# A change to a kernel

A Trainium2 kernel in Tile for eight cores. Each change is traced through the code before it is run; then its result is given, and at the end why.

## The inputs

From the reference program:

~~~python
kernel_name = 'mk_seq_preln_d1_jaxref_r8_0cb931'
~~~

The reference program's inputs, by name, type and shape, before any split over the cores:

~~~text
L0_attn_x: bfloat16 [4, 512, 128]
L0_attn_W_B: bfloat16 [128, 128]
L0_attn_b_B: bfloat16 [128]
L0_attn_W_C: bfloat16 [128, 128]
L0_attn_b_C: bfloat16 [128]
L0_attn_W_dt1: bfloat16 [128, 32]
L0_attn_b_dt1: bfloat16 [32]
L0_attn_W_dt2: bfloat16 [32, 128]
L0_attn_b_dt2: bfloat16 [128]
L0_attn_omega_base: bfloat16 [128]
L0_attn_D: bfloat16 [128]
L0_attn_W_out: bfloat16 [128, 128]
L0_attn_b_out: bfloat16 [128]
L0_ffn_Wr: bfloat16 [8, 128]
L0_ffn_W1: bfloat16 [8, 512, 128]
L0_ffn_W2: bfloat16 [8, 128, 512]
L0_ffn_W3: bfloat16 [8, 512, 128]
~~~

## The kernel

This version passes the check below.

~~~python
import math
import concourse.bass as bass
from concourse import mybir
from concourse.libnrt import PhysicalAddress, get_dma_mask_from_physical, logical_to_physical_core_id
ACT = mybir.ActivationFunctionType
ALU = mybir.AluOpType
AX = mybir.AxisListType
ET = mybir.EngineType
F32 = mybir.dt.float32
BF = mybir.dt.bfloat16
FH = mybir.dt.float16
I32 = mybir.dt.int32
GROUPS = [list(range(8))]
RANKS = ("core_a", "core_b", "hbm")
MAGIC = 12582912.0
NE = 8
CAP = 72
NS = 7 * CAP
def input_shard_spec():
    return {
        "L0_attn_x": (("core_a", "core_b"), None, None),
        "L0_ffn_W1": (RANKS, None, None),
        "L0_ffn_W2": (RANKS, None, None),
        "L0_ffn_W3": (RANKS, None, None),
    }
def kernel(tc, ins, outs):
    nc = tc.nc
    out = outs[0]
    P = 128
    def row(name):
        return ins[name][:].rearrange("(o n) -> o n", o=1)
    with tc.tile_pool(name="c", bufs=1) as cp, tc.tile_pool(name="w", bufs=4) as wp, \
            tc.tile_pool(name="ps", bufs=2, space=bass.MemoryType.PSUM) as pp, \
            tc.tile_pool(name="p1", bufs=1, space=bass.MemoryType.PSUM) as p1, \
            tc.manual_schedule(engines={ET.PE, ET.DVE, ET.Activation, ET.Pool, ET.SP}):
        def ps(tag, dt=F32):
            t = pp.tile([P, 512], F32, name="ps_" + tag, tag=tag)
            return t if dt == F32 else t[:].bitcast(dt)
        mm = nc.tensor.matmul
        def add(o, l, r):
            mm(o, l, r, start=False, stop=True, skip_group_check=True)
        def load(t, src):
            nc.sync.dma_start(out=t, in_=src)
        def col(name):
            return ins[name][:].rearrange("(n o) -> n o", o=1)
        xt = cp.tile([P, 2, 2, P], BF, name="xt")
        load(xt[:], ins["L0_attn_x"][0].rearrange("(c p t) d -> p c t d", c=2, p=P))
        wd1 = cp.tile([P, 32], BF, name="wd1")
        load(wd1[:], ins["L0_attn_W_dt1"][:, :])
        wz = cp.tile([P, 2, P], BF, name="wz")
        nc.vector.memset(wz[:], 0.0)
        bz = cp.tile([P, 1], BF, name="bz")
        nc.vector.memset(bz[:], 0.0)
        nc.vector.memset(bz[32:33, :], 1.0)
        load(wz[0:32, 0], ins["L0_attn_W_dt2"][:, :])
        load(bz[0:32, :], col("L0_attn_b_dt1"))
        load(wz[32:33, 0], row("L0_attn_b_dt2"))
        load(wz[32:33, 1], row("L0_attn_b_B"))
        w13 = cp.tile([P, 2, 4, P], BF, name="w13")
        load(w13[:, 0], ins["L0_ffn_W1"][0].rearrange("(p b) d -> p b d", p=P))
        wb = cp.tile([P, P], BF, name="wb")
        load(wb[:], ins["L0_attn_W_B"][:, :])
        rows = cp.tile([1, 3, P], BF, name="rows")
        load(rows[:, 0], row("L0_attn_omega_base"))
        load(w13[:, 1], ins["L0_ffn_W3"][0].rearrange("(p b) d -> p b d", p=P))
        wr = cp.tile([NE, P], BF, name="wr")
        load(wr[:], ins["L0_ffn_Wr"][:, :])
        dcol = cp.tile([P, 2], BF, name="dcol")
        load(dcol[:, 0:1], col("L0_attn_D"))
        wo = cp.tile([P, P], BF, name="wo")
        load(wo[:], ins["L0_attn_W_out"][:, :])
        wc = cp.tile([P, P], BF, name="wc")
        load(wc[:], ins["L0_attn_W_C"][:, :])
        load(rows[:, 1], row("L0_attn_b_C"))
        w2n = cp.tile([P, 512], BF, name="w2n")
        load(w2n[:], ins["L0_ffn_W2"][0])
        load(rows[:, 2], row("L0_attn_b_out"))
        load(dcol[:, 1:2], col("L0_attn_b_out"))
        scr = cp.tile([P, 2], F32, name="scr")
        hpi = cp.tile([P, 1], F32, name="hpi")
        nc.vector.memset(hpi[:], math.pi / 2)
        ncap = cp.tile([1, 1], F32, name="ncap")
        nc.vector.memset(ncap[:], -float(CAP))
        nc.scalar.activation(out=scr[:, 0:1], in_=hpi[:], func=ACT.Softplus)
        nhalf = cp.tile([P, 2], F32, name="nhalf")
        nc.vector.memset(nhalf[:], -0.5)
        zer = cp.tile([1, 512], BF, name="zer")
        nc.vector.memset(zer[:], 0.0)
        win = cp.tile([P, 2, P], FH, name="win")
        zero = cp.tile([P, 512], FH, name="zero")
        nc.vector.memset(zero[:], 0.0)
        onb = cp.tile([P, 256], BF, name="onb")
        nc.gpsimd.memset(onb[:], 1.0)
        onh = cp.tile([P, P], FH, name="onh")
        def diag(name, dt, one, n=P):
            t = cp.tile([P, P], dt, name=name)
            nc.gpsimd.affine_select(out=t[0:n, 0:n], in_=one[0:n, 0:n], pattern=[[-1, n]], base=0, channel_multiplier=1,
                                    compare_op=ALU.is_equal, fill=0.0)
            return t
        idb = diag("idb", BF, onb)
        nc.gpsimd.memset(onh[:], 1.0)
        idh = diag("idh", FH, onh)
        def ramp(j, base):
            nc.gpsimd.affine_select(out=win[:, j], in_=onh[:], pattern=[[1, P]], base=base, channel_multiplier=-1,
                                    compare_op=ALU.is_ge, fill=0.0)
        strict, tri = win[:, 0], win[:, 1]
        ramp(0, -1)
        ramp(1, 0)
        def rsqrt(v, name):
            ve = cp.tile([P, 2], F32, name=name + "e")
            nc.vector.tensor_scalar(out=ve[:], in0=v, scalar1=1e-5, scalar2=None, op0=ALU.add)
            y = cp.tile([P, 2], F32, name=name)
            nc.gpsimd.tensor_tensor(out=y[:], in0=ve[:], in1=nhalf[:], op=ALU.pow)
            return y
        idle = p1.tile([P, 512], F32, name="idle")
        def busy(n, w=128, first=False, at=None):
            for _ in range(n):
                mm((idle if at is None else at)[:, 256:256 + w], onb[:, 0:P], onb[:, 0:1].to_broadcast([P, w]), start=first, stop=True, skip_group_check=True)
        busy(1, 256, True)
        pid = nc.partition_id(engines=[ET.DVE, ET.PE])
        half = pid % 2
        def own(a, j):
            return a[:, j].rearrange("p t f -> p (t f)")[:, bass.ds(half * P, P)]
        w13T = cp.tile([P, 2, 512], BF, name="w13T")
        w2T = cp.tile([P, 512], BF, name="w2T")
        wall13 = cp.tile([P, NE, 2, 512], BF, name="wall13")
        wall2 = cp.tile([P, NE, 512], BF, name="wall2")
        def wtrans(j):
            pt = ps("t", BF) if j != 1 else p1.tile([P, 512], F32, name="w3t", tag="m")[:].bitcast(BF)
            for b in range(4):
                src = w13[:, j, b] if j < 2 else w2n[:].rearrange("d (f b) -> d b f", b=4)[:, b]
                nc.tensor.transpose(pt[:, b * P:(b + 1) * P], src, idb[:])
            return pt[:, 0:512]
        busy(4, 256)
        busy(1)
        pv = ps("h", BF)
        nc.tensor.transpose(pv[0:32, 0:P], wd1[:], idb[:])
        wd1T = cp.tile([32, P], BF, name="wd1T")
        nc.scalar.copy(out=wd1T[:], in_=pv[0:32, 0:P])
        busy(2, 256)
        pw = ps("h")
        mm(pw[:, 0:P], wd1T[:], wz[0:32, 0], start=True, stop=True)
        w12 = cp.tile([P, P], FH, name="w12")
        nc.scalar.copy(out=w12[:], in_=pw[:, 0:P])
        busy(2, 256)
        busy(1)
        mv = cp.tile([P, 4, 2], F32, name="mv")
        xn = cp.tile([P, 2, 2, P], FH, name="xn")
        xnT = cp.tile([P, 2, 2, P], FH, name="xnT")
        st = cp.tile([P, 4, 6], F32, name="st")
        rstd = []
        for c in range(2):
            for k in (2 * c, 2 * c + 1):
                nc.vector.bn_stats(out=st[:, k], in_=xt[:, c, k % 2])
            for k in (2 * c, 2 * c + 1):
                nc.vector.bn_aggr(out=mv[:, k], in_=st[:, k])
            rstd.append(rsqrt(mv[:, 2 * c:2 * c + 2, 1], f"r{c}"))
        cc_ = tc.collective(replica_groups=GROUPS, shared_outs=[wall13[:], wall2[:]], sems=3)
        cc = cc_.__enter__()
        sw = cc.sems
        iot = cp.tile([P, NS], FH, name="iot")
        nc.gpsimd.iota(iot[:], pattern=[[1, NS]], base=1, channel_multiplier=0, allow_small_or_imprecise_dtypes=True)
        sid = cp.tile([P, 7], F32, name="sid")
        nc.gpsimd.iota(sid[:], pattern=[[-CAP, 7]], base=6 * CAP + 1, channel_multiplier=1, allow_small_or_imprecise_dtypes=True)
        brow = cp.tile([1, 7], FH, name="brow")
        nc.gpsimd.iota(brow[:], pattern=[[-CAP, 7]], base=6 * CAP + 1, channel_multiplier=0, allow_small_or_imprecise_dtypes=True)
        zbs = []
        pts = []
        for c in range(2):
            zb = ps("z")
            zbs.append(zb)
            mm(zb[:].rearrange("p (k t s) -> p k t s", k=2, t=2), bz[:].to_broadcast([P, P]),
               wz[:].unsqueeze(2).to_broadcast([P, 2, 2, P]), start=True, stop=True)
            if c:
                pom = ps("h")
                mm(pom[:, 0:P], onb[0:1, 0:P], rows[:, 0], start=True, stop=True)
            pt = ps("t", FH)
            for t in range(2):
                k = 2 * c + t
                nc.vector.tensor_scalar(out=xn[:, c, t], in0=xt[:, c, t], scalar1=mv[:, k, 0:1], scalar2=rstd[c][:, t:t + 1],
                                        op0=ALU.subtract, op1=ALU.mult)
                nc.tensor.transpose(pt[:, t * P:(t + 1) * P], xn[:, c, t], idh[:])
            nc.scalar.copy(out=xnT[:, c].rearrange("p t f -> p (t f)"), in_=pt[:, 0:256])
        omc = cp.tile([P, P], FH, name="omc")
        nc.vector.tensor_scalar(out=omc[:], in0=pom[:, 0:P], scalar1=1.0 / (2 * math.pi), scalar2=None, op0=ALU.mult)
        wst = cp.tile([NE, 6], F32, name="wst")
        nc.vector.bn_stats(out=wst[:], in_=wr[:])
        wmv = cp.tile([NE, 2], F32, name="wmv")
        nc.vector.bn_aggr(out=wmv[:], in_=wst[:])
        wrc = cp.tile([NE, P], FH, name="wrc")
        nc.vector.tensor_scalar(out=wrc[:], in0=wr[:], scalar1=wmv[:, 0:1], scalar2=None, op0=ALU.subtract)
        cs = cp.tile([P, 2, 2, 2, P], FH, name="cs")
        prd = cp.tile([P, 2, 2, 2, P], FH, name="prd")
        dw = cp.tile([P, 2, 2, P], FH, name="dw")
        con = cp.tile([P, 2, 2, P], FH, name="con")
        dt = cp.tile([P, 2, 2, P], FH, name="dt")
        kk = cp.tile([P, 2, 256], F32, name="kk")
        rr = cp.tile([P, 2, 2, P], F32, name="rr")
        ra = cp.tile([P, 2, 2, P], F32, name="ra")
        for c in range(2):
            zb = zbs[c]
            for t in range(2):
                add(zb[:, t * P:(t + 1) * P], xnT[:, c, t], w12[:])
            for t in range(2):
                add(zb[:, (2 + t) * P:(3 + t) * P], xnT[:, c, t], wb[:])
            nc.scalar.activation(out=dt[:, c].rearrange("p t s -> p (t s)"), in_=zb[:, 0:256], func=ACT.Softplus)
            if c == 0:
                nc.vector.tensor_copy(out=w13T[:, 0], in_=wtrans(0))
        pt3 = wtrans(1)
        nc.scalar.activation(out=scr[:, 1:2], in_=dt[:, 1, 0, 0:1], func=ACT.Silu)
        diagD = cp.tile([P, P], BF, name="diagD")
        nc.gpsimd.tensor_tensor(out=diagD[:], in0=idb[:], in1=dcol[:, 0:1].to_broadcast([P, P]), op=ALU.mult)
        xnTf = xnT[:].rearrange("p c t f -> p (c t f)")
        xtf = xt[:].rearrange("p c t f -> p (c t f)")
        phs = []
        def phase(c):
            ph = ps("h")
            phs.append(ph)
            phv = ph[:, 0:256].rearrange("p (t s) -> p t s", t=2)
            if c:
                for t in range(2):
                    mm(phv, onh[:], dw[:, 0, t].unsqueeze(1).to_broadcast([P, 2, P]), start=t == 0, stop=True, skip_group_check=True)
            mm(phv, tri, dw[:, c, 0].unsqueeze(1).to_broadcast([P, 2, P]), start=c == 0, stop=True, skip_group_check=True)
            add(ph[:, 0:P], strict, dw[:, c, 1])
            add(ph[:, P:256], tri, dw[:, c, 1])
        def content(c, eng):
            eng.tensor_tensor(out=con[:, c].rearrange("p t s -> p (t s)"), in0=zbs[c][:, 256:512], in1=xn[:, c].rearrange("p t s -> p (t s)"), op=ALU.mult)
        def rnd(c):
            nc.vector.tensor_scalar(out=kk[:, c], in0=phs[c][:, 0:256], scalar1=MAGIC, scalar2=MAGIC, op0=ALU.add, op1=ALU.subtract)
        def rem(c):
            nc.vector.tensor_tensor(out=rr[:, c].rearrange("p t s -> p (t s)"), in0=phs[c][:, 0:256], in1=kk[:, c], op=ALU.subtract)
        def mag(c):
            nc.vector.tensor_scalar(out=ra[:, c].bitcast(I32), in0=rr[:, c].bitcast(I32), scalar1=0x7FFFFFFF, scalar2=None, op0=ALU.bitwise_and)
        for c in range(2):
            nc.vector.tensor_tensor(out=dw[:, c], in0=dt[:, c], in1=omc[:].unsqueeze(1).to_broadcast([P, 2, P]), op=ALU.mult)
            phase(c)
            if c == 0:
                content(0, nc.vector)
        pp1 = ps("t", BF)
        nc.tensor.transpose(pp1[:, 0:P], wo[:], idb[:])
        for j in range(2):
            nc.tensor.transpose(pp1[:, (j + 1) * P:(j + 2) * P], own(xt, j), idb[:])
        pcT = ps("t")
        mm(pcT[:, 0:256], rows[:, 1], onb[0:1, 0:256], start=True, stop=True)
        for j in range(2):
            add(pcT[:, j * P:(j + 1) * P], wc[:], own(xnT, j))
        pys = [idle]
        def py_prep(j):
            pv = pys[j][:, 0:P]
            mm(pys[j][:], onh[:], zero[:], start=True, stop=True)
            add(pv, onb[0:1, 0:P], rows[:, 2])
            add(pv, idb[:], own(xt, j))
            add(pv, own(xnT, j), diagD[:])
        py_prep(0)
        rnd(0)
        gate = cp.tile([P, 1], F32, name="gate")
        nc.gpsimd.tensor_copy(out=gate[:], in_=kk[:, 0, 0:1])
        inc = [cc.remote_dma_broadcast_einops(wall13[:, :, 0], w13T[:, 0], remote_sem=sw[0], repeat="R p f -> S p R f")]
        rem(0)
        rnd(1)
        mag(0)
        rem(1)
        mag(1)
        for c in range(2):
            nc.scalar.activation(out=cs[:, c, :, 1], in_=rr[:, c], func=ACT.Sin, scale=6.283185)
            nc.scalar.activation(out=cs[:, c, :, 0], in_=ra[:, c], func=ACT.Sin, scale=-6.283185, bias=hpi[:])
        nc.scalar.copy(out=w13T[:, 1], in_=pt3)
        inc.append(cc.remote_dma_broadcast_einops(wall13[:, :, 1], w13T[:, 1], remote_sem=sw[1], repeat="R p f -> S p R f"))
        pmem = [ps("z"), ps("z")]
        pys.append(p1.tile([P, 512], F32, name="py1", tag="m"))
        acc0, accr = idle[:, 256:512], pys[1][:, 256:512]
        pp2 = ps("h", FH)
        nc.tensor.transpose(pp2[:, 0:NE], wrc[:], idh[0:NE, 0:NE])
        wrT = cp.tile([P, 3, NE], FH, name="wrT")
        nc.scalar.copy(out=wrT[:, 0], in_=pp2[:, 0:NE])
        wxT = cp.tile([P, 3, P], BF, name="wxT")
        nc.scalar.copy(out=wxT[:].rearrange("p k f -> p (k f)"), in_=pp1[:, 0:384])
        CT = cp.tile([P, 256], F32, name="CT")
        nc.scalar.copy(out=CT[:], in_=pcT[:, 0:256])
        busy(1, 128, True, pmem[0])
        busy(11, at=pmem[0])
        wsel = win[:].rearrange("p b m -> p (b m)")[:, bass.ds(half * P, P)]
        def products(c):
            for t in range(2):
                nc.vector.tensor_tensor(out=prd[:, c, t], in0=cs[:, c, t], in1=con[:, c, t].unsqueeze(1).to_broadcast([P, 2, P]), op=ALU.mult)
        def gain(j, w, c, t):
            mm(pmem[j][:, 0:256], w, prd[:, c, t].rearrange("p k s -> p (k s)"), start=(c, t) == (0, 0), stop=(c, t) == (j, 1))
        products(0)
        content(1, nc.vector)
        gain(0, tri, 0, 0)
        gain(0, wsel, 0, 1)
        gain(1, onh[:], 0, 0)
        gain(1, onh[:], 0, 1)
        products(1)
        py_prep(1)
        pp3 = ps("h")
        mm(pp3[:, 0:NE], wxT[:, 0], wrT[:, 0], start=True, stop=True)
        gain(1, tri, 1, 0)
        gain(1, wsel, 1, 1)
        u = cp.tile([P, 2, 2, P], BF, name="u")
        retT = cp.tile([P, 2, P], BF, name="retT")
        prT = []
        def weigh(j):
            nc.vector.tensor_tensor(out=u[:, j].rearrange("p k s -> p (k s)"), in0=pmem[j][:, 0:256],
                                    in1=cs[:, j].rearrange("p t k s -> p (t k s)")[:, bass.ds(half * 256, 256)], op=ALU.mult)
        def turn(j):
            prT.append(ps("t"))
            mm(prT[j][:, 0:P], u[:, j, 0], idb[:], start=True, stop=False)
            mm(prT[j][:, 0:P], u[:, j, 1], idb[:], start=False, stop=True)
        weigh(0)
        nc.vector.tensor_tensor(out=wrT[:, 1], in0=wrT[:, 0], in1=dcol[:, 0:1].to_broadcast([P, NE]), op=ALU.mult)
        weigh(1)
        turn(0)
        nc.scalar.copy(out=wrT[:, 2], in_=pp3[:, 0:NE])
        pl = ps("z")
        mm(pl[:, 0:16].rearrange("p (t e) -> p t e", t=2), dcol[:, 1:2].to_broadcast([P, P]), wrT[:, 0].unsqueeze(1).to_broadcast([P, 2, NE]), start=True, stop=True)
        for j in range(2):
            add(pl[:, j * NE:(j + 1) * NE], wxT[:, 1 + j], wrT[:, 0])
            add(pl[:, j * NE:(j + 1) * NE], own(xnT, j), wrT[:, 1])
        turn(1)
        dum = ps("z")
        busy(1, 256, True, dum)
        st2 = cp.tile([P, 2, 6], F32, name="st2")
        mv2 = cp.tile([P, 2, 2], F32, name="mv2")
        for j in range(2):
            nc.vector.tensor_tensor(out=retT[:, j], in0=prT[j][:, 0:P], in1=CT[:, j * P:(j + 1) * P], op=ALU.mult)
            add(pl[:, j * NE:(j + 1) * NE], retT[:, j], wrT[:, 2])
            add(pys[j][:, 0:P], retT[:, j], wo[:])
        nc.scalar.copy(out=w2T[:], in_=wtrans(2))
        inc.append(cc.remote_dma_broadcast_einops(wall2[:], w2T[:], remote_sem=sw[2], repeat="R p f -> S p R f"))
        for k in range(2):
            cc.wait_inc(sw[k], inc[k], acquire=[wall13[:, :, k]])
        cc.wait_inc(sw[2], inc[2], acquire=[wall2[:]])
        cc_.__exit__(None, None, None)
        busy(4, 256, at=dum)
        plv = pl[:, 0:16].rearrange("p (t e) -> p t e", t=2)
        nc.vector.bn_stats(out=st2[:, 0], in_=pys[0][:, 0:P])
        mo = cp.tile([P, 2], F32, name="mo")
        nc.vector.tensor_reduce(out=mo[:], in_=plv[:, :, 1:NE], op=ALU.max, axis=AX.X)
        nc.vector.bn_stats(out=st2[:, 1], in_=pys[1][:, 0:P])
        msk = cp.tile([P, 2, 7], FH, name="msk")
        nc.vector.tensor_tensor(out=msk[:], in0=plv[:, :, 1:NE], in1=mo[:].unsqueeze(2).to_broadcast([P, 2, 7]), op=ALU.is_equal)
        pk = ps("h")
        pkv = pk[:, 0:14].rearrange("p (t e) -> p t e", t=2)
        mm(pkv, onh[0:1, :], brow[:].unsqueeze(1).to_broadcast([1, 2, 7]), start=True, stop=True)
        for (a, t, s) in ((strict, 0, 0), (onh[:], 1, 0), (strict, 1, 1)):
            add(pkv[:, t], a, msk[:, s])
        pn = ps("t")
        for t in range(2):
            mm(pn[0:1, 0:7], onh[:, 0:1], msk[:, t], start=t == 0, stop=t == 1)
        over = cp.tile([1, 7], F32, name="over")
        flg = cp.tile([1, 1], F32, name="flg")
        nc.scalar.activation(out=over[:], in_=pn[0:1, 0:7], func=ACT.Relu, bias=ncap[:], accum_out=flg[:])
        for j in range(2):
            nc.vector.bn_aggr(out=mv2[:, j], in_=st2[:, j])
        yr = rsqrt(mv2[:, :, 1], "r2")
        sp = cp.tile([P, 2, 7], F32, name="sp")
        nc.vector.tensor_tensor(out=sp[:], in0=pkv, in1=msk[:], op=ALU.mult)
        ma = cp.tile([P, 2], F32, name="ma")
        nc.vector.tensor_tensor(out=ma[:], in0=plv[:, :, 0], in1=mo[:], op=ALU.max)
        pos = cp.tile([P, 2], F32, name="pos")
        nc.vector.tensor_reduce(out=pos[:], in_=sp[:], op=ALU.max, axis=AX.X)
        xn2 = cp.tile([P, 2, P], FH, name="xn2")
        xn2T = cp.tile([P, 256], FH, name="xn2T")
        pm = cp.tile([P, 2, NS], FH, name="pm")
        def onehot(t):
            nc.vector.tensor_scalar(out=pm[:, t], in0=iot[:], scalar1=pos[:, t:t + 1], scalar2=None, op0=ALU.is_equal)
        onehot(0)
        pt = ps("t", FH)
        px = ps("t")
        busy(4, 256, at=dum)
        spill = nc.values_load(flg[:].bitcast(I32), engines=[ET.PE, ET.Activation, ET.Pool])
        busy(1, 256, at=dum)
        nb = cp.tile([P, 1], F32, name="nb")
        nc.vector.scalar_tensor_tensor(out=nb[:], in0=mv2[:, 1, 0:1], scalar=-1.0, in1=yr[:, 1:2], op0=ALU.mult, op1=ALU.mult)
        nc.vector.tensor_scalar(out=xn2[:, 0], in0=pys[0][:, 0:P], scalar1=mv2[:, 0, 0:1], scalar2=yr[:, 0:1], op0=ALU.subtract, op1=ALU.mult)
        nc.scalar.activation(out=xn2[:, 1], in_=pys[1][:, 0:P], func=ACT.Identity, scale=yr[:, 1:2], bias=nb[:])
        def every_token():
            nc.gpsimd.memset(sid[:], -1.0)
            pt2 = ps("h", FH)
            for t in range(2):
                nc.tensor.transpose(pt2[:, t * P:(t + 1) * P], xn2[:, t], idh[:])
            xe = cp.tile([P, 256], FH, name="xe")
            nc.scalar.copy(out=xe[:], in_=pt2[:, 0:256])
            left = cp.tile([P, 2], F32, name="left")
            nc.gpsimd.memset(left[:], 1.0)
            for e in range(1, 8):
                me = wp.tile([P, 2], F32, name="me")
                nc.gpsimd.tensor_tensor(out=me[:], in0=left[:], in1=msk[:, :, e - 1], op=ALU.mult)
                nc.gpsimd.tensor_tensor(out=left[:], in0=left[:], in1=me[:], op=ALU.subtract)
                hs = []
                for qq in range(2):
                    pa, p3 = ps("h"), ps("h")
                    for pz, m in ((pa, 0), (p3, 1)):
                        for j in range(2):
                            b = (2 * qq + j) * P
                            mm(pz[:, j * 256:(j + 1) * 256], wall13[:, e, m, b:b + P], xe[:], start=True, stop=True)
                    da = wp.tile([P, 512], BF, name="da")
                    nc.scalar.activation(out=da[:], in_=pa[:], func=ACT.Silu)
                    db = wp.tile([P, 512], F32, name="db")
                    nc.scalar.copy(out=db[:], in_=p3[:])
                    dh = wp.tile([P, 512], BF, name="dh")
                    nc.gpsimd.tensor_tensor(out=dh[:], in0=da[:], in1=db[:], op=ALU.mult)
                    hs.append(dh)
                for t in range(2):
                    po = ps("h")
                    for b in range(4):
                        mm(po[:, 0:P], hs[b // 2][:, (b % 2) * 256 + t * P:(b % 2) * 256 + (t + 1) * P], wall2[:, e, b * P:(b + 1) * P],
                           start=b == 0, stop=b == 3)
                    do = wp.tile([P, P], BF, name="do")
                    nc.scalar.activation(out=do[:], in_=po[:, 0:P], func=ACT.Identity, scale=me[:, t:t + 1])
                    add(accr[:, t * P:(t + 1) * P], idb[:], do[:])
        with tc.If(spill != 0):
            every_token()
        onehot(1)
        dp = cp.tile([P, 2, P], FH, name="dp")
        for t in range(2):
            nc.vector.tensor_scalar(out=dp[:, t], in0=idh[:], scalar1=pos[:, t:t + 1], scalar2=None, op0=ALU.mult)
        for t in range(2):
            nc.tensor.transpose(pt[:, t * P:(t + 1) * P], xn2[:, t], idh[:])
        nc.scalar.copy(out=xn2T[:], in_=pt[:, 0:256])
        x1 = cp.tile([P, 2, P], F32, name="x1")
        for t in range(2):
            nc.scalar.copy(out=x1[:, t], in_=pys[t][:, 0:P])
        for t in range(2):
            mm(px[:, 0:NS], xn2[:, t], pm[:, t], start=t == 0, stop=t == 1)
        lsh = cp.tile([P, 2, NE], F32, name="lsh")
        nc.vector.tensor_tensor(out=lsh[:], in0=plv, in1=ma[:].unsqueeze(2).to_broadcast([P, 2, NE]), op=ALU.subtract)
        lsc = cp.tile([P, 2, NE], F32, name="lsc")
        nc.vector.tensor_tensor(out=lsc[:], in0=lsh[:], in1=yr[:].unsqueeze(2).to_broadcast([P, 2, NE]), op=ALU.mult)
        th = cp.tile([P, 2, NE], F32, name="th")
        xs = cp.tile([P, 7, CAP], FH, name="xs")
        xsf = xs[:].rearrange("p e c -> p (e c)")
        pmT = cp.tile([P, 7, 256], FH, name="pmT")
        F4 = 4 * CAP
        hq = {}
        obs = {}
        def up0(qq):
            pa, p3 = ps("z"), ps("h")
            for pz, m in ((pa, 0), (p3, 1)):
                for j in range(2):
                    b = (2 * qq + j) * P
                    mm(pz[:, j * 256:(j + 1) * 256], wall13[:, 0, m, b:b + P], xn2T[:], start=True, stop=True)
            sl_ = wp.tile([P, 512], BF, name="sl_")
            nc.scalar.activation(out=sl_[:], in_=pa[:], func=ACT.Silu)
            hh = wp.tile([P, 512], BF, name="hh")
            nc.vector.tensor_tensor(out=hh[:], in0=p3[:], in1=sl_[:], op=ALU.mult)
            hq["0%d" % qq] = hh
        def down0(qq):
            hh = hq["0%d" % qq]
            for j in range(2):
                b = (2 * qq + j) * P
                for t in range(2):
                    add(acc0[:, t * P:(t + 1) * P], hh[:, j * 256 + t * P: j * 256 + (t + 1) * P], wall2[:, 0, b:b + P])
        def up(e):
            pa, p3 = ps("z"), ps("h")
            for pz, m in ((pa, 0), (p3, 1)):
                for b in range(4):
                    mm(pz[:, b * CAP:(b + 1) * CAP], wall13[:, e, m, b * P:(b + 1) * P], xs[:, 7 - e], start=True, stop=True)
            sl_ = wp.tile([P, 512], BF, name="sl_")
            nc.scalar.activation(out=sl_[:, 0:F4], in_=pa[:, 0:F4], func=ACT.Silu)
            hh = wp.tile([P, 512], BF, name="hh")
            nc.vector.tensor_tensor(out=hh[:, 0:F4], in0=p3[:, 0:F4], in1=sl_[:, 0:F4], op=ALU.mult)
            hq[e] = hh
        def down(e):
            hh = hq[e]
            po = ps("t")
            for b in range(4):
                mm(po[0:CAP, 0:P], hh[:, b * CAP:(b + 1) * CAP], wall2[:, e, b * P:(b + 1) * P], start=b == 0, stop=b == 3)
            ob = wp.tile([P, P], BF, name="ob")
            nc.scalar.copy(out=ob[0:CAP, :], in_=po[0:CAP, 0:P])
            obs[e] = ob
        def back(e):
            for t in range(2):
                add(accr[:, t * P:(t + 1) * P], pmT[0:CAP, e - 1, t * P:(t + 1) * P], obs[e][0:CAP, :])
        def slots(e, eng=nc.vector):
            eng.tensor_scalar(out=pmT[:, e - 1], in0=pbs[:], scalar1=sid[:, e - 1:e], scalar2=None, op0=ALU.is_equal)
        pb = ps("t")
        for t in range(2):
            mm(pb[:, t * P:(t + 1) * P], onh[:], dp[:, t], start=True, stop=True)
        pbs = cp.tile([P, 256], FH, name="pbs")
        nc.vector.tensor_copy(out=pbs[:], in_=pb[:, 0:256])
        H = 4 * CAP
        nc.scalar.copy(out=xsf[:, NS - H:NS], in_=px[:, NS - H:NS])
        nc.scalar.activation(out=th[:], in_=lsc[:], func=ACT.Tanh, scale=0.5)
        every = cp.tile([P, 4, 2, 2, P], BF, name="every")
        cf_ = tc.collective(replica_groups=GROUPS, shared_outs=[every[:]], sems=2)
        cf = cf_.__enter__()
        recv = cf.sems
        for e in (4, 5, 6, 7):
            slots(e, nc.gpsimd)
        for e in (1,):
            slots(e)
        tp = cp.tile([P, 2, NE], F32, name="tp")
        nc.vector.tensor_scalar(out=tp[:], in0=th[:], scalar1=1.0, scalar2=None, op0=ALU.add)
        tm = cp.tile([P, 2, NE], F32, name="tm")
        nc.vector.tensor_scalar(out=tm[:], in0=th[:], scalar1=-1.0, scalar2=1.0, op0=ALU.mult, op1=ALU.add)
        slots(2)
        tr = cp.tile([P, 2, NE], F32, name="tr")
        nc.vector.reciprocal(out=tr[:], in_=tm[:])
        ex = cp.tile([P, 2, NE], F32, name="ex")
        nc.vector.tensor_tensor(out=ex[:], in0=tp[:], in1=tr[:], op=ALU.mult)
        up0(0)
        up0(1)
        nc.scalar.copy(out=xsf[:, 0:NS - H], in_=px[:, 0:NS - H])
        es = cp.tile([P, 2], F32, name="es")
        nc.vector.tensor_reduce(out=es[:], in_=ex[:], op=ALU.add, axis=AX.X)
        em = cp.tile([P, 2], F32, name="em")
        nc.vector.tensor_reduce(out=em[:], in_=ex[:, :, 1:NE], op=ALU.max, axis=AX.X)
        slots(3)
        den = cp.tile([P, 2], F32, name="den")
        nc.vector.tensor_tensor(out=den[:], in0=em[:], in1=ex[:, :, 0], op=ALU.add)
        den2 = cp.tile([P, 2], F32, name="den2")
        rden = cp.tile([P, 2], F32, name="rden")
        g0 = cp.tile([P, 2], F32, name="g0")
        g1 = cp.tile([P, 2], F32, name="g1")
        y = cp.tile([P, 2, P], F32, name="y")
        for e in range(1, 8):
            up(e)
            if e == 1:
                down0(0)
            elif e == 2:
                down0(1)
            else:
                down(e - 2)
            if e > 4:
                back(e - 4)
            if e == 1:
                nc.vector.scalar_tensor_tensor(out=den2[:], in0=es[:], scalar=1e-9, in1=den[:], op0=ALU.mult, op1=ALU.max)
            if e == 2:
                nc.vector.reciprocal(out=rden[:], in_=den2[:])
            if e == 3:
                nc.vector.tensor_tensor(out=g0[:], in0=ex[:, :, 0], in1=rden[:], op=ALU.mult)
                nc.vector.tensor_tensor(out=g1[:], in0=em[:], in1=rden[:], op=ALU.mult)
            if e in (4, 5):
                t = e - 4
                nc.vector.scalar_tensor_tensor(out=y[:, t], in0=acc0[:, t * P:(t + 1) * P], scalar=g0[:, t:t + 1], in1=x1[:, t], op0=ALU.mult, op1=ALU.add)
        down(6)
        back(4)
        back(5)
        down(7)
        back(6)
        back(7)
        yo = every[:, 0, :, 0]
        for t in range(2):
            nc.vector.scalar_tensor_tensor(out=yo[:, t], in0=accr[:, t * P:(t + 1) * P], scalar=g1[:, t:t + 1], in1=y[:, t], op0=ALU.mult, op1=ALU.add)
        outv = out[:, :, :].rearrange("b (c p t) d -> p b c (t d)", c=2, p=P)
        def place(arm, r):
            return PhysicalAddress.from_phys(logical_to_physical_core_id(arm.logical - arm.logical % 8 + r, arm.node_id_4), node_id=arm.node_id_4)
        def mask(a, b):
            return get_dma_mask_from_physical(a.phys, b.phys)
        for arm in tc.SwitchCoreId([ET.Pool, ET.SP]):
            dst = place(arm, 0)
            r = arm.logical % 8
            if r:
                for j in range(2):
                    cf.remote_dma(every[:, r // 2, j, r % 2], yo[:, j], remote_sem=recv[r // 4], pid=dst.pnc, routing_id=dst.rid,
                                  dma_engine_mask=mask(arm.pa, dst))
            else:
                cf.wait_entry_barrier(synchronizes=[])
                for k in range(2):
                    part = every[:, 2 * k:2 * k + 2]
                    cf.wait_inc(recv[k], sum(2 * mask(place(arm, q), dst).bit_count() for q in range(4 * k, 4 * k + 4) if q), acquire=[part])
                    nc.sync.dma_start(out=outv[:, 2 * k:2 * k + 2], in_=part.rearrange("p b c t d -> p b c (t d)"))
        cf_.__exit__(None, None, None)
~~~

## The check

Each version is built for the chip and then run in the instruction-level simulator with its race detector on. The run must end, and the outputs must be finite and agree with the reference within bounds. A version can fail by a data race, a semaphore race, a deadlock, NaN or inf, wrong values, a read of memory that it has not written, or a refusal by the build. The simulator fills memory that was never written with NaN and refuses most reads of bytes that still belong to an earlier tile. Tile gives a tile its slot at its first write; tiles of one tag take their slots in the order in which the code first writes them, while other ready work may be reordered; a deadlock over slots is found when the kernel is built.

## Change 1, to the kernel above

~~~diff
--- before.py
+++ after.py
@@ -126,7 +126,7 @@
         wall13 = cp.tile([P, NE, 2, 512], BF, name="wall13")
         wall2 = cp.tile([P, NE, 512], BF, name="wall2")
         def wtrans(j):
-            pt = ps("t", BF) if j != 1 else p1.tile([P, 512], F32, name="w3t", tag="m")[:].bitcast(BF)
+            pt = ps("t", BF) if j == 0 else p1.tile([P, 512], F32, name="wt", tag="m")[:].bitcast(BF)
             for b in range(4):
                 src = w13[:, j, b] if j < 2 else w2n[:].rearrange("d (f b) -> d b f", b=4)[:, b]
                 nc.tensor.transpose(pt[:, b * P:(b + 1) * P], src, idb[:])
@@ -267,9 +267,8 @@
         nc.scalar.copy(out=w13T[:, 1], in_=pt3)
         inc.append(cc.remote_dma_broadcast_einops(wall13[:, :, 1], w13T[:, 1], remote_sem=sw[1], repeat="R p f -> S p R f"))
         pmem = [ps("z"), ps("z")]
-        pys.append(p1.tile([P, 512], F32, name="py1", tag="m"))
-        acc0, accr = idle[:, 256:512], pys[1][:, 256:512]
         pp2 = ps("h", FH)
+        pys.append(ps("h"))
         nc.tensor.transpose(pp2[:, 0:NE], wrc[:], idh[0:NE, 0:NE])
         wrT = cp.tile([P, 3, NE], FH, name="wrT")
         nc.scalar.copy(out=wrT[:, 0], in_=pp2[:, 0:NE])
@@ -277,8 +276,9 @@
         nc.scalar.copy(out=wxT[:].rearrange("p k f -> p (k f)"), in_=pp1[:, 0:384])
         CT = cp.tile([P, 256], F32, name="CT")
         nc.scalar.copy(out=CT[:], in_=pcT[:, 0:256])
+        py_prep(1)
         busy(1, 128, True, pmem[0])
-        busy(11, at=pmem[0])
+        busy(2, at=pmem[0])
         wsel = win[:].rearrange("p b m -> p (b m)")[:, bass.ds(half * P, P)]
         def products(c):
             for t in range(2):
@@ -292,9 +292,6 @@
         gain(1, onh[:], 0, 0)
         gain(1, onh[:], 0, 1)
         products(1)
-        py_prep(1)
-        pp3 = ps("h")
-        mm(pp3[:, 0:NE], wxT[:, 0], wrT[:, 0], start=True, stop=True)
         gain(1, tri, 1, 0)
         gain(1, wsel, 1, 1)
         u = cp.tile([P, 2, 2, P], BF, name="u")
@@ -311,13 +308,24 @@
         nc.vector.tensor_tensor(out=wrT[:, 1], in0=wrT[:, 0], in1=dcol[:, 0:1].to_broadcast([P, NE]), op=ALU.mult)
         weigh(1)
         turn(0)
+        pp3 = ps("h")
+        mm(pp3[:, 0:NE], wxT[:, 0], wrT[:, 0], start=True, stop=True)
         nc.scalar.copy(out=wrT[:, 2], in_=pp3[:, 0:NE])
         pl = ps("z")
         mm(pl[:, 0:16].rearrange("p (t e) -> p t e", t=2), dcol[:, 1:2].to_broadcast([P, P]), wrT[:, 0].unsqueeze(1).to_broadcast([P, 2, NE]), start=True, stop=True)
         for j in range(2):
             add(pl[:, j * NE:(j + 1) * NE], wxT[:, 1 + j], wrT[:, 0])
             add(pl[:, j * NE:(j + 1) * NE], own(xnT, j), wrT[:, 1])
+        pt4 = wtrans(2)
         turn(1)
+        nc.scalar.copy(out=w2T[:], in_=pt4)
+        inc.append(cc.remote_dma_broadcast_einops(wall2[:], w2T[:], remote_sem=sw[2], repeat="R p f -> S p R f"))
+        for k in range(2):
+            cc.wait_inc(sw[k], inc[k], acquire=[wall13[:, :, k]])
+        cc.wait_inc(sw[2], inc[2], acquire=[wall2[:]])
+        cc_.__exit__(None, None, None)
+        acc = p1.tile([P, 512], F32, name="acc", tag="m")
+        acc0, accr = acc[:, 0:256], acc[:, 256:512]
         dum = ps("z")
         busy(1, 256, True, dum)
         st2 = cp.tile([P, 2, 6], F32, name="st2")
@@ -326,13 +334,8 @@
             nc.vector.tensor_tensor(out=retT[:, j], in0=prT[j][:, 0:P], in1=CT[:, j * P:(j + 1) * P], op=ALU.mult)
             add(pl[:, j * NE:(j + 1) * NE], retT[:, j], wrT[:, 2])
             add(pys[j][:, 0:P], retT[:, j], wo[:])
-        nc.scalar.copy(out=w2T[:], in_=wtrans(2))
-        inc.append(cc.remote_dma_broadcast_einops(wall2[:], w2T[:], remote_sem=sw[2], repeat="R p f -> S p R f"))
-        for k in range(2):
-            cc.wait_inc(sw[k], inc[k], acquire=[wall13[:, :, k]])
-        cc.wait_inc(sw[2], inc[2], acquire=[wall2[:]])
-        cc_.__exit__(None, None, None)
-        busy(4, 256, at=dum)
+        mm(acc[:], onh[:], zero[:], start=True, stop=True)
+        busy(3, 256, at=dum)
         plv = pl[:, 0:16].rearrange("p (t e) -> p t e", t=2)
         nc.vector.bn_stats(out=st2[:, 0], in_=pys[0][:, 0:P])
         mo = cp.tile([P, 2], F32, name="mo")
@@ -435,23 +438,18 @@
         F4 = 4 * CAP
         hq = {}
         obs = {}
-        def up0(qq):
+        def up0(b):
             pa, p3 = ps("z"), ps("h")
             for pz, m in ((pa, 0), (p3, 1)):
-                for j in range(2):
-                    b = (2 * qq + j) * P
-                    mm(pz[:, j * 256:(j + 1) * 256], wall13[:, 0, m, b:b + P], xn2T[:], start=True, stop=True)
+                mm(pz[:, 0:256], wall13[:, 0, m, b * P:(b + 1) * P], xn2T[:], start=True, stop=True)
             sl_ = wp.tile([P, 512], BF, name="sl_")
-            nc.scalar.activation(out=sl_[:], in_=pa[:], func=ACT.Silu)
+            nc.scalar.activation(out=sl_[:, 0:256], in_=pa[:, 0:256], func=ACT.Silu)
             hh = wp.tile([P, 512], BF, name="hh")
-            nc.vector.tensor_tensor(out=hh[:], in0=p3[:], in1=sl_[:], op=ALU.mult)
-            hq["0%d" % qq] = hh
-        def down0(qq):
-            hh = hq["0%d" % qq]
-            for j in range(2):
-                b = (2 * qq + j) * P
-                for t in range(2):
-                    add(acc0[:, t * P:(t + 1) * P], hh[:, j * 256 + t * P: j * 256 + (t + 1) * P], wall2[:, 0, b:b + P])
+            nc.vector.tensor_tensor(out=hh[:, 0:256], in0=p3[:, 0:256], in1=sl_[:, 0:256], op=ALU.mult)
+            hq["0%d" % b] = hh
+        def down0(b):
+            for t in range(2):
+                add(acc0[:, t * P:(t + 1) * P], hq["0%d" % b][:, t * P:(t + 1) * P], wall2[:, 0, b * P:(b + 1) * P])
         def up(e):
             pa, p3 = ps("z"), ps("h")
             for pz, m in ((pa, 0), (p3, 1)):
@@ -487,54 +485,52 @@
         cf_ = tc.collective(replica_groups=GROUPS, shared_outs=[every[:]], sems=2)
         cf = cf_.__enter__()
         recv = cf.sems
-        for e in (4, 5, 6, 7):
+        for e in (3, 4, 5, 6, 7):
             slots(e, nc.gpsimd)
-        for e in (1,):
-            slots(e)
         tp = cp.tile([P, 2, NE], F32, name="tp")
-        nc.vector.tensor_scalar(out=tp[:], in0=th[:], scalar1=1.0, scalar2=None, op0=ALU.add)
         tm = cp.tile([P, 2, NE], F32, name="tm")
-        nc.vector.tensor_scalar(out=tm[:], in0=th[:], scalar1=-1.0, scalar2=1.0, op0=ALU.mult, op1=ALU.add)
-        slots(2)
         tr = cp.tile([P, 2, NE], F32, name="tr")
-        nc.vector.reciprocal(out=tr[:], in_=tm[:])
         ex = cp.tile([P, 2, NE], F32, name="ex")
-        nc.vector.tensor_tensor(out=ex[:], in0=tp[:], in1=tr[:], op=ALU.mult)
-        up0(0)
-        up0(1)
-        nc.scalar.copy(out=xsf[:, 0:NS - H], in_=px[:, 0:NS - H])
-        es = cp.tile([P, 2], F32, name="es")
-        nc.vector.tensor_reduce(out=es[:], in_=ex[:], op=ALU.add, axis=AX.X)
-        em = cp.tile([P, 2], F32, name="em")
-        nc.vector.tensor_reduce(out=em[:], in_=ex[:, :, 1:NE], op=ALU.max, axis=AX.X)
-        slots(3)
-        den = cp.tile([P, 2], F32, name="den")
-        nc.vector.tensor_tensor(out=den[:], in0=em[:], in1=ex[:, :, 0], op=ALU.add)
-        den2 = cp.tile([P, 2], F32, name="den2")
-        rden = cp.tile([P, 2], F32, name="rden")
-        g0 = cp.tile([P, 2], F32, name="g0")
-        g1 = cp.tile([P, 2], F32, name="g1")
+        es, em, den, den2, rden, g0, g1 = (cp.tile([P, 2], F32, name=n) for n in ("es", "em", "den", "den2", "rden", "g0", "g1"))
+        v = nc.vector
+        v.tensor_scalar(out=tp[:], in0=th[:], scalar1=1.0, scalar2=None, op0=ALU.add)
+        v.tensor_scalar(out=tm[:], in0=th[:], scalar1=-1.0, scalar2=1.0, op0=ALU.mult, op1=ALU.add)
+        gates = [
+            lambda: v.reciprocal(out=tr[:], in_=tm[:]),
+            lambda: slots(1),
+            lambda: v.tensor_tensor(out=ex[:], in0=tp[:], in1=tr[:], op=ALU.mult),
+            lambda: slots(2),
+            lambda: (v.tensor_reduce(out=es[:], in_=ex[:], op=ALU.add, axis=AX.X),
+                     v.tensor_reduce(out=em[:], in_=ex[:, :, 1:NE], op=ALU.max, axis=AX.X)),
+            lambda: v.tensor_tensor(out=den[:], in0=em[:], in1=ex[:, :, 0], op=ALU.add),
+            lambda: v.scalar_tensor_tensor(out=den2[:], in0=es[:], scalar=1e-9, in1=den[:], op0=ALU.mult, op1=ALU.max),
+            lambda: v.reciprocal(out=rden[:], in_=den2[:]),
+            lambda: (v.tensor_tensor(out=g0[:], in0=ex[:, :, 0], in1=rden[:], op=ALU.mult),
+                     v.tensor_tensor(out=g1[:], in0=em[:], in1=rden[:], op=ALU.mult)),
+        ]
+        ys = cp.tile([P, 2, P], F32, name="ys")
         y = cp.tile([P, 2, P], F32, name="y")
-        for e in range(1, 8):
-            up(e)
-            if e == 1:
-                down0(0)
-            elif e == 2:
-                down0(1)
-            else:
-                down(e - 2)
-            if e > 4:
-                back(e - 4)
-            if e == 1:
-                nc.vector.scalar_tensor_tensor(out=den2[:], in0=es[:], scalar=1e-9, in1=den[:], op0=ALU.mult, op1=ALU.max)
-            if e == 2:
-                nc.vector.reciprocal(out=rden[:], in_=den2[:])
-            if e == 3:
-                nc.vector.tensor_tensor(out=g0[:], in0=ex[:, :, 0], in1=rden[:], op=ALU.mult)
-                nc.vector.tensor_tensor(out=g1[:], in0=em[:], in1=rden[:], op=ALU.mult)
-            if e in (4, 5):
-                t = e - 4
-                nc.vector.scalar_tensor_tensor(out=y[:, t], in0=acc0[:, t * P:(t + 1) * P], scalar=g0[:, t:t + 1], in1=x1[:, t], op0=ALU.mult, op1=ALU.add)
+        def first():
+            for t in range(2):
+                nc.scalar.activation(out=ys[:, t], in_=acc0[:, t * P:(t + 1) * P], func=ACT.Identity, scale=g0[:, t:t + 1])
+            nc.gpsimd.tensor_tensor(out=y[:], in0=ys[:], in1=x1[:], op=ALU.add)
+        ups = [(up0, 0), (up0, 1), (up, 1), (up0, 2), (up, 2), (up0, 3), (up, 3), (up, 4), (up, 5), (up, 6), (up, 7)]
+        seen = []
+        for k, (f, a) in enumerate(ups):
+            f(a)
+            if gates:
+                gates.pop(0)()
+            if k == 1:
+                nc.scalar.copy(out=xsf[:, 0:NS - H], in_=px[:, 0:NS - H])
+            if k > 1:
+                f, a = ups[k - 2]
+                (down0 if f == up0 else down)(a)
+                if f == up:
+                    seen.append(a)
+                    if len(seen) > 2:
+                        back(seen[-3])
+            if k == 8:
+                first()
         down(6)
         back(4)
         back(5)
~~~

### Trace

1. The diff, hunk by hunk.
 - `wtrans`: only j == 0 stays on tag "t"; j = 1 and 2 use `p1` tag "m" (bufs=1).
 - `py1` leaves "m" for `ps("h")`; the early `acc0, accr` lines go.
 - `py_prep(1)` moves before the `pmem[0]` busy work; busy shrinks from 11 to 2.
 - `pp3` moves after `turn(0)`; `wtrans(2)` comes before `turn(1)`; the w2 copy, send, waits and collective exit move before the `retT` loop; `acc` is a new tile on "m".
 - `mm(acc[:], onh[:], zero[:], start=True, stop=True)` clears `acc`; busy 4 becomes 3.
 - `up0`/`down0` take one 128-column block, 0 to 3.
 - The tail is rebuilt with `gates`, `ups`, `first()`, new tile `ys`; `slots(3)` goes to Pool.

2. PSUM total. Tags z, t, h have two banks each, so 6; `idle` and "m" one each: 8 of 8. `acc` has no tag of its own, so the count stays 8.

3. Tag "m": the `wt` of `wtrans(1)`, then the `wt` of `wtrans(2)`, then `acc`. The first `wt` is last read by `nc.scalar.copy(out=w13T[:, 1], in_=pt3)`, which needs only `wtrans(1)`. The second `wt` is read by `nc.scalar.copy(out=w2T[:], in_=pt4)`, issued before the first write of `acc`. On PE the order is `wtrans(2)`, `turn(1)`, the loop's adds, the clear of `acc`. The ACT copy needs nothing after `wtrans(2)`. No cycle.

4. Tag "h" around `py1`. First writes run: `ph0`, `ph1`, `pp2`, `py1`, `pp3`, `pk`. `pp2` takes a slot after `rem(0)`, `py1` the other after `rem(1)`; the DVE sequence `rnd(0)` to `mag(1)` needs no PE work after `phase(1)`. `pp3` can take `pp2`'s slot after the `wrT[:, 0]` copy. `pk` follows `pp3`, freed by the `wrT[:, 2]` copy, while `py1` stays live until the `x1[:, 1]` copy.
 Would `pk` be tied to `py1`'s slot? Strict rotation would be fatal: the `x1` copy sits on ACT behind the `xn2T` copy, whose transposes follow `pk` on PE. Slots are allocated from a free pool, though, so `pk` takes the free one.

5. `every_token` is the sharper case: `pa, p3 = ps("h"), ps("h")` with `py1` still held. Only one "h" slot circulates there. `pt2` takes it after `sp` has read `pk`; the `xe` copy frees it. At e = 1, qq = 0: `pa` gets four matmul pieces' worth of space and two matmuls; the first matmul of `p3` must find a slot, and it waits for `pa`'s reader, `nc.scalar.activation(out=da[:], in_=pa[:], func=ACT.Silu)`. That activation needs only `pa`, and nothing earlier on ACT needs `p3`. So PE stalls, ACT runs, `p3` proceeds, `db` frees it for the next `pa`. `po` is freed by `do`, and the add into `accr` comes after `do`. At e = 7 the pattern is the same. Correction of wording: `pa` simply has two matmuls of 256 columns. The body is serialised, not cyclic; it does require that the builder lets ACT advance past a blocked PE, which per-engine ordering implies.

6. Contents of `py1`. `py_prep(1)` writes all 512 columns with start, then adds the bias, x and D terms; its operands `xt`, `xnT`, `diagD`, `rows` are written earlier. The later add of `retT` uses start=False in that bank. No other start write reaches it, since `pp3` and `pk` have another bank.

7. Contents of `acc`. PSUM rule: start clears bits over the bank, then a matmul without it adds where bits are set. The clear writes all 512 columns on 128 partitions, so both halves hold zero with bits set. `down0`, `back` and the spill adds all use `add`. The clear precedes `every_token` and every `down0` on PE. `idle[:, 256:512]` is no longer read.

8. `pmem[0]`: the busy writes reach columns 256 to 383; `gain(0, tri, 0, 0)` restarts with start=True on 0:256, and only 0:256 is read. Its slot needs `content(0)`, early on DVE. `gain(1, …)` first writes `pmem[1]` after `content(1)`. `pl` follows `weigh(0)`, `dum` follows `weigh(1)`. All are earlier in DVE order.

9. Tag "t": `pp1` and `pcT` are freed by the `wxT` and `CT` copies before `turn(0)` and `turn(1)`; `wtrans(2)` is no longer on this tag. `pn` and `pt` then take the `prT` slots after the `retT` products. `px` is freed by the k == 1 `xsf` copy, before the first `po` at k = 4.

10. Collective. All three sends are appended before the three `wait_inc` calls; semaphores and `inc` indices are unchanged. No send depends on a wait. The first use of `wall13`/`wall2` comes after the acquires. Exit precedes `cf`'s entry.

11. The `ups` loop, by hand.
 - k = 0: `up0(0)`, gate `tr` after `tp` and `tm`.
 - k = 1: `up0(1)`, `slots(1)`, then the copy of the rest of `xs`, columns 0 to 215.
 - k = 2: `up(1)` reads `xs[:, 6]`, columns 432 to 503, already copied; gate `ex`; `down0(0)`.
 - k = 4: `up(2)`, gates `es`, `em`; `down(1)`.
 - k = 7: `rden`; `down0(3)`, the last into `acc0`.
 - k = 8: `up(5)`, gate `g0`, `g1`; `down(3)`; `back(1)`; then `first()`.
 - k = 10: `up(7)`; `down(5)`; `back(3)`.
 Nine gates are popped at k = 0 to 8, so none remains. After the loop come down 6, back 4, 5, down 7, back 6, 7: every expert once. Are the `down0` blocks complete? `ups` holds (up0, 0..3) at 0, 1, 3, 5, drained at k = 2, 3, 5, 7.

12. `wp` has four slots per tag. `hh` is live for k, k-1, k-2: three. `ob` is live for at most three. `sl_` dies at once. Partial tiles are read only in 0:256 or 0:F4, the parts written.

13. `first()`: ACT reads PSUM `acc0` with `g0` as scale into SBUF `ys`; Pool adds SBUF `ys` and `x1`. Pool touches no PSUM. `y` is read by the final DVE op. ACT's read shares a bank with PE's `back(1)` and `back(2)`; same-bank accesses of two engines within a tensor are serialised by Tile, which avoids the PSUM collision the Trainium skill describes. `g0` on DVE waits for `up(5)`'s Silu, issued earlier on ACT. No cycle.

14. Weighing: arithmetic is unchanged and every new read has an earlier writer. The riskiest access is `p3` in `every_token` with one free "h" slot, closed by the `da` activation that reads only `pa`; next is `pk`, which relies on the free pool. A build-time slot deadlock is the main alternative. The forecast is a pass.

Verdict before the run: it passes the check (chance of passing: 74 in 100).

### Result

The version deadlocked.

~~~text
concourse.bass_interp.DeadlockException: Deadlock detected!
Tile ps_h_444 (needed by I-442, BassTileConditionalBlock from kernel.py::416) is waiting for a slot of tag 'h' of pool 'ps' (bufs=2); only 1 of that tag's slots is held (by ps_h_322), but this control-flow block can't start until as many are free as its body uses.
If the tiles on a line above must be live at the same time, raise bufs= for their tag or give some of them another tag.
Core 0, ins I-756, InstMatmult from kernel.py::423 deadlocked waiting for instruction I-442, BassTileConditionalBlock from kernel.py::416 to start in instruction I-756
Core 0, ins I-757, InstMatmult from kernel.py::423 deadlocked waiting for instruction I-756, InstMatmult from kernel.py::423 to start in instruction I-757
Core 0, ins I-758, InstTensorCopy from kernel.py::424 deadlocked waiting for instruction I-757, InstMatmult from kernel.py::423 to complete in instruction I-758
Core 0, ins I-758, InstTensorCopy from kernel.py::424 deadlocked waiting for instruction I-756, InstMatmult from kernel.py::423 to complete in instruction I-758
Core 0, ins I-758, InstTensorCopy from kernel.py::424 deadlocked waiting for instruction I-442, BassTileConditionalBlock from kernel.py::416 to start in instruction I-758
Core 0, ins I-760, InstTensorCopy from kernel.py::427 deadlocked waiting for instruction I-758, InstTensorCopy from kernel.py::424 to start in instruction I-760
Core 0, ins I-761, InstTensorCopy from kernel.py::427 deadlocked waiting for instruction I-760, InstTensorCopy from kernel.py::427 to start in instruction I-761
Core 0, ins I-762, InstMatmult from kernel.py::429 deadlocked waiting for instruction I-757, InstMatmult from kernel.py::423 to start in instruction I-762
Core 0, ins I-762, InstMatmult from kernel.py::429 deadlocked waiting for instruction I-756, InstMatmult from kernel.py::423 to start in instruction I-762
Core 0, ins I-763, InstMatmult from kernel.py::429 deadlocked waiting for instruction I-756, InstMatmu
~~~

## Trying a fix

The message says that the conditional block I-442 needs `ps_h_444` from tag "h", has one slot of that tag held by `ps_h_322`, and cannot start until as many are free as its body uses. The body is `every_token`, with `pa, p3 = ps("h"), ps("h")`. The change's `pys.append(ps("h"))` makes `py1` the likely holder: it is released only by the `x1[:, 1]` copy, which ACT issues after the block. I-756 to I-762, all later, wait behind it; the end of the message is cut. Step 5 supposed that one circulating slot was enough. One repair is to give the body a tag with two free slots. "z" still holds `pl` for `lsh`, and "m" holds `acc`. Both "t" slots are free: `prT` and `pn` are read earlier, `pt` and `px` first written later.

~~~diff
--- before.py
+++ after.py
@@ -381,5 +381,5 @@
         def every_token():
             nc.gpsimd.memset(sid[:], -1.0)
-            pt2 = ps("h", FH)
+            pt2 = ps("t", FH)
             for t in range(2):
                 nc.tensor.transpose(pt2[:, t * P:(t + 1) * P], xn2[:, t], idh[:])
@@ -394,5 +394,5 @@
                 hs = []
                 for qq in range(2):
-                    pa, p3 = ps("h"), ps("h")
+                    pa, p3 = ps("t"), ps("t")
                     for pz, m in ((pa, 0), (p3, 1)):
                         for j in range(2):
@@ -407,5 +407,5 @@
                     hs.append(dh)
                 for t in range(2):
-                    po = ps("h")
+                    po = ps("t")
                     for b in range(4):
                         mm(po[:, 0:P], hs[b // 2][:, (b % 2) * 256 + t * P:(b % 2) * 256 + (t + 1) * P], wall2[:, e, b * P:(b + 1) * P],
~~~

All body tiles now draw on "t", whose last holders before the block are released by the `retT` products and the `over` activation, none of which needs the block. PSUM stays at eight banks. The `tile()` calls of `pt` and `px` precede the block, but slots come at first write, so they should hold nothing. The main risks are that reading of slot order and a fault in the rebuilt tail, which the deadlock hid. A pass is expected. Chance of passing: 85 in 100.

The patched version passed the check.

The pass confirms that the block can start once its body draws on "t", and bears out the reading that `pt` and `px` hold no slot before their first writes. Together with the failed run it puts the body's need at two slots: one free slot was too few, and "t" has two. Only the body's PSUM tiles were moved to "t"; its SBUF tiles still come from `wp` and `cp`. The pass does not show how the patched version behaves on a chip, where it was not run. The patch cures the fault and takes back no part of the change.

## Why change 1 failed

Before the change `py1` sat on "m" and `pk` was the last "h" tile written ahead of the block, read for the last time by `sp`. Both "h" slots could then be free in time. After the change `py1` holds one of them until the `x1[:, 1]` copy, which comes after the block.

On a chip. The build stops while the instructions are being ordered, so no program exists and nothing reaches a chip.

The trace in hindsight. Step 5 went wrong. It found the right pair, "`pa, p3 = ps("h"), ps("h")` with `py1` still held", and then closed it with "PE stalls, ACT runs, `p3` proceeds". It treated the body as ordinary code whose tiles take slots one by one. An `If` body is scheduled as one unit, so its slots have to be available before it starts. Comparing the "h" slots left at the block with the two tiles asked for in one line of the body would have shown the risk.

Step 14 ranked this place as riskiest and a slot deadlock as the main alternative, yet repeated the same closing. Step 4's free-pool reading agrees with the message, which shows only one "h" slot held when the block waits.

To carry over. When a change moves a tile that lives across a `tc.If` onto a tag that the conditional body also uses, subtract the tiles held across the block that the body does not itself use from `bufs` and compare the rest with what the body uses (at most `bufs`), even if the body's tiles could take turns in straight-line code.
